# A change to a kernel

A Trainium2 kernel in Tile. Each change is traced through the code before it is run; then its result is given, and at the end why.

## The inputs

From the reference program:

~~~python
kernel_name = 'mk_prb_d1_jaxref_r8_dc11f1'
_drawn_inputs = setup_inputs
def setup_inputs(seed: int=0):
    np.random.seed(seed)
    _w = jnp.asarray
    def _L0_attn_setup():
        import jax, jax.numpy as jnp
        import numpy as np
        D_MODEL = 128
        SCALE = float(np.sqrt(D_MODEL))
        key = jax.random.key(seed)
        k1, k2, k3 = jax.random.split(key, 3)
        input_data = jax.random.normal(k1, (4, 256, D_MODEL), dtype=jnp.float32)
        qk = jax.random.normal(k2, (D_MODEL, D_MODEL), dtype=jnp.float32) / SCALE
        ov = jax.random.normal(k3, (D_MODEL, D_MODEL), dtype=jnp.float32) / SCALE
        return {'input_data': input_data, 'qk': qk, 'ov': ov}
    _L0_attn_in = _L0_attn_setup()
    def _L0_ffn_setup():
        import jax, jax.numpy as jnp
        import numpy as np
        B, S, D, F, E = (8, 128, 128, 512, 8)
        EPS = 1e-05
        key = jax.random.key(seed)
        ks = jax.random.split(key, 4)
        s = 0.02
        return {'input_features': jax.random.normal(ks[0], (B, S, D), jnp.float32), 'centroids': jax.random.normal(ks[1], (E, D), jnp.float32) * 0.1, 'ln_g': jnp.ones((E, D), jnp.float32), 'ln_b': jnp.zeros((E, D), jnp.float32), 'w1': jax.random.normal(ks[2], (E, D, F), jnp.float32) * s, 'b1': jnp.zeros((E, F), jnp.float32), 'w2': jax.random.normal(ks[3], (E, F, D), jnp.float32) * s, 'b2': jnp.zeros((E, D), jnp.float32)}
    _L0_ffn_in = _L0_ffn_setup()
    _d = {'L0_attn_input_data': _L0_attn_in['input_data'], 'L0_attn_qk': _L0_attn_in['qk'], 'L0_attn_ov': _L0_attn_in['ov'], 'L0_ffn_centroids': _L0_ffn_in['centroids'], 'L0_ffn_ln_g': _L0_ffn_in['ln_g'], 'L0_ffn_ln_b': _L0_ffn_in['ln_b'], 'L0_ffn_w1': _L0_ffn_in['w1'], 'L0_ffn_b1': _L0_ffn_in['b1'], 'L0_ffn_w2': _L0_ffn_in['w2'], 'L0_ffn_b2': _L0_ffn_in['b2']}
    _x0 = _d['L0_attn_input_data']
    _d['L0_attn_input_data'] = jax.random.normal(jax.random.fold_in(jax.random.key(seed), 1), (2, 2048, 128), dtype=_x0.dtype)
    del _x0
    return _d
def setup_inputs(seed=0):
    import zlib
    import numpy as np
    out = dict(_drawn_inputs(seed))
    spreads = {'L0_ffn_ln_g': (1.0, 0.6),
     'L0_ffn_ln_b': (0.0, 2.0),
     'L0_ffn_b1': (0.0, 0.635),
     'L0_ffn_b2': (0.0, 0.1)}
    factors = {}
    for name, (base, spread) in spreads.items():
        noise = np.random.default_rng([zlib.crc32(name.encode()), seed]).standard_normal(out[name].shape)
        drawn = base * np.exp(spread * noise) if base else spread * noise
        out[name] = jnp.asarray(drawn.astype(out[name].dtype))
    for name, factor in factors.items():
        out[name] = (out[name] * factor).astype(out[name].dtype)
    return out
~~~

## The kernel

This version passes the check below.

~~~python
from contextlib import ExitStack
import concourse.bass as bass
import concourse.tile as tile
from concourse import mybir
from concourse.masks import make_causal_mask, make_identity
from concourse._compat import with_exitstack
F32 = mybir.dt.float32
F16 = mybir.dt.float16
BF16 = mybir.dt.bfloat16
I32 = mybir.dt.int32
AF = mybir.ActivationFunctionType
ALU = mybir.AluOpType
AX = mybir.AxisListType
EPS = 1e-5
EXPONENT = 0x7F800000
@with_exitstack
def kernel_body(
    ctx: ExitStack,
    tc: tile.TileContext,
    x: bass.AP,
    qk: bass.AP,
    ov: bass.AP,
    centroids: bass.AP,
    ln_g: bass.AP,
    ln_b: bass.AP,
    w1: bass.AP,
    b1: bass.AP,
    w2: bass.AP,
    b2: bass.AP,
    out: bass.AP,
):
    nc = tc.nc
    B, S, D = x.shape
    E, _, F = w1.shape
    P = 128
    GT = 4
    G = GT * P
    NG = B * S // G
    GB = S // G
    NT = B * S // P
    NTOK = B * S
    NFC = F // P
    NDYN = NT - 1
    NTILE = E + NDYN
    W = 4 * F
    assert D == P and S % G == 0 and F == 512 and S <= 2048 and E == 8 and NT == 32
    XS = 1.0
    X2S = 1.0
    PS = 1.0
    const = ctx.enter_context(tc.tile_pool(name="const", bufs=1))
    whole = ctx.enter_context(tc.tile_pool(name="whole", bufs=NG))
    two = ctx.enter_context(tc.tile_pool(name="two", bufs=2))
    big = ctx.enter_context(tc.tile_pool(name="big", bufs=5))
    small = ctx.enter_context(tc.tile_pool(name="small", bufs=4))
    ps_mm = ctx.enter_context(tc.tile_pool(name="ps_mm", bufs=3, space=bass.MemoryType.PSUM))
    ps_sc = ctx.enter_context(tc.tile_pool(name="ps_sc", bufs=2, space=bass.MemoryType.PSUM))
    ps_o = ctx.enter_context(tc.tile_pool(name="ps_o", bufs=1, space=bass.MemoryType.PSUM))
    x2_d = nc.dram_tensor("x2_rows", (NTOK, 2 * D), F16, kind="Internal").ap()
    y_d = nc.dram_tensor("y_rows", (NTOK, D), F32, kind="Internal").ap()
    x_t = x.rearrange("b (g j p) d -> (b g) p j d", j=GT, p=P)
    out_t = out.rearrange("b (g j p) d -> (b g) p j d", j=GT, p=P)
    x2_t = x2_d.rearrange("(g j p) d -> g p j d", j=GT, p=P)
    y_t = y_d.rearrange("(g j p) d -> g p j d", j=GT, p=P)
    def flat(t):
        return t.rearrange("p a b -> p (a b)")
    def C(name, shape, dtype=F32):
        return const.tile(shape, dtype, tag=name, name=name)
    xs = [whole.tile([P, GT, D], F32, tag="x", name=f"x_{g}") for g in range(NG)]
    qk_sb = C("qk_sb", [P, D])
    cen = C("cen", [E, D])
    lnr = C("lnr", [E, 2, D])
    b1_sb = C("b1_sb", [E, F])
    b2_sb = C("b2_sb", [E, D])
    ov_sb = C("ov_sb", [P, D])
    nc.sync.dma_start(out=xs[0], in_=x_t[0])
    nc.scalar.dma_start(out=qk_sb, in_=qk)
    nc.scalar.dma_start(out=cen, in_=centroids)
    for g in range(1, NG):
        nc.sync.dma_start(out=xs[g], in_=x_t[g])
    nc.scalar.dma_start(out=lnr[:, 0, :], in_=ln_g)
    nc.scalar.dma_start(out=lnr[:, 1, :], in_=ln_b)
    nc.scalar.dma_start(out=b1_sb, in_=b1)
    nc.scalar.dma_start(out=b2_sb, in_=b2)
    nc.scalar.dma_start(out=ov_sb, in_=ov)
    raw = []
    for k in range(E // 2):
        t = big.tile([P, 8, G], F16, tag="pT", name=f"raw_{k}")
        raw.append(t.rearrange("p a b -> p (a b)").bitcast(F32).rearrange("p (e h f) -> p e h f", e=2, h=2))
    for e in range(E):
        r = raw[e // 2][:, e % 2]
        nc.sync.dma_start(out=r[:, 0, :], in_=w1[e])
        nc.sync.dma_start(
            out=r[:, 1, :].rearrange("p (c d) -> p c d", c=NFC),
            in_=w2[e].rearrange("(c p) d -> p c d", p=P),
        )
    ident = C("ident", [P, P])
    make_identity(nc, ident)
    onesf = C("onesf", [P, P])
    nc.gpsimd.memset(onesf, 1.0)
    cmask = two.tile([P, P], F32, tag="tmpc", name="cmask")
    make_causal_mask(nc, cmask, mask_val=-1.0e30)
    identb = C("identb", [P, P], BF16)
    nc.scalar.copy(identb, ident)
    cmaskb = C("cmaskb", [P, P], BF16)
    nc.scalar.copy(cmaskb, cmask)
    onesb = C("onesb", [P, P], BF16)
    nc.gpsimd.memset(onesb, 1.0)
    def iota(name, shape, pattern, base=0, mult=0, dtype=F32):
        t = C(name, shape, dtype)
        nc.gpsimd.iota(
            t, pattern, base=base, channel_multiplier=mult, allow_small_or_imprecise_dtypes=True
        )
        return t
    tri = C("tri", [P, P], BF16)
    nc.gpsimd.affine_select(
        tri, onesb, pattern=[[1, P]], compare_op=ALU.is_gt, fill=0.0, base=0, channel_multiplier=-1
    )
    before = C("before", [NT, NT, E], BF16)
    nc.gpsimd.affine_select(
        before,
        onesb[0:NT, 0:1].unsqueeze(2).to_broadcast([NT, NT, E]),
        pattern=[[1, NT], [0, E]],
        compare_op=ALU.is_gt,
        fill=0.0,
        base=0,
        channel_multiplier=-1,
    )
    rev = iota("rev", [P, NT, E], [[0, NT], [-1, E]], base=E)
    cols = iota("cols", [P, P], [[1, P]], dtype=F16)
    tilenum = iota("tilenum", [P, NTILE], [[1, NTILE]], dtype=F16)
    tok = C("tok", [P, NT], F16)
    for h, (lo, base) in enumerate(((0, -NTOK // 2), (NT // 2, 1))):
        nc.gpsimd.iota(
            tok[:, lo : lo + NT // 2],
            [[P, NT // 2]],
            base=base,
            channel_multiplier=1,
            allow_small_or_imprecise_dtypes=True,
        )
    eP = iota("eP", [P, E], [[P, E]])
    ePrev = iota("ePrev", [P, E], [[-P, E]], base=(E - 1) * P)
    dynnum = iota("dynnum", [P, NDYN], [[1, NDYN]])
    lower = C("lower", [P, E, E])
    nc.gpsimd.affine_select(
        lower,
        onesf[:, 0 : E * E].rearrange("p (a b) -> p a b", a=E),
        pattern=[[1, E], [-1, E]],
        compare_op=ALU.is_gt,
        fill=0.0,
        base=0,
        channel_multiplier=0,
    )
    rowi = iota("rowi", [96, 1], [[0, 1]], mult=1, dtype=I32)
    nc.vector.tensor_scalar(rowi, rowi, 31, None, ALU.bitwise_and)
    rowf = C("rowf", [96, 1])
    nc.vector.tensor_copy(rowf, rowi)
    def mm(name, shape=None, dtype=F32):
        return ps_mm.tile(shape or [P, G], dtype, tag="mm", name=name)
    def rsqrt_guess(dst, src):
        nc.vector.tensor_scalar(
            dst.bitcast(I32), src.bitcast(I32), 1, None, ALU.arith_shift_right
        )
        nc.vector.tensor_scalar(
            dst.bitcast(I32), dst.bitcast(I32), -1.0, float(0x5F3759DF), ALU.mult, ALU.add
        )
    def rsqrt(dst, src, n, name):
        rsqrt_guess(dst, src)
        t = small.tile([P, n], F32, tag="newton", name=f"newton_{name}")
        for _ in range(3):
            nc.vector.scalar_tensor_tensor(t, dst, -0.5, dst, ALU.mult, ALU.mult)
            nc.vector.tensor_tensor(t, t, src, ALU.mult)
            nc.vector.scalar_tensor_tensor(dst, t, 1.5, dst, ALU.add, ALU.mult)
    def pow2(dst, squares, n, factor, name):
        t = small.tile([P, n], F32, tag="pw", name=f"pw_{name}")
        rsqrt_guess(t, squares)
        nc.vector.tensor_scalar(t.bitcast(I32), t.bitcast(I32), EXPONENT, None, ALU.bitwise_and)
        nc.vector.tensor_scalar(dst, t, factor, None, ALU.mult)
    tr = mm("ps_tr0")
    nc.tensor.transpose(tr[:, 0:E], cen, ident[:E, :E])
    cT = C("cT", [P, E])
    nc.vector.tensor_copy(cT, tr[:, 0:E])
    sq = small.tile([P, 2], F32, tag="sq", name="sq")
    junk = two.tile([P, F], BF16, tag="junk", name="junk_qk")
    nc.scalar.activation(junk[:, 0:D], qk_sb, AF.Square, accum_out=sq[:, 0:1])
    nc.scalar.activation(junk[:, 0:E], cT, AF.Square, accum_out=sq[:, 1:2])
    nrm = mm("ps_nrm0")
    nc.tensor.matmul(nrm[:, 0:2], lhsT=onesf, rhs=sq, start=True, stop=True)
    sqs = small.tile([P, 2], F32, tag="sqs", name="sqs")
    nc.vector.tensor_scalar(sqs, nrm[:, 0:2], 130.0, 1e-30, ALU.mult, ALU.max)
    s_qc = C("s_qc", [P, 2])
    pow2(s_qc, sqs, 2, 1024.0, "qc")
    inv_qc = C("inv_qc", [P, 2])
    nc.vector.reciprocal(inv_qc, s_qc)
    sscale = C("sscale", [P, 1])
    nc.vector.tensor_scalar(
        sscale, inv_qc[:, 0:1], 1.0 / (XS * XS * float(D) ** 0.5), None, ALU.mult
    )
    nascale = C("nascale", [P, 1])
    nc.vector.tensor_scalar(nascale, inv_qc[:, 1:2], -1.0 / XS, None, ALU.mult)
    qks = C("qks", [P, 2, D], F16)
    nc.scalar.activation(qks[:, 0, :], qk_sb, AF.Copy, scale=s_qc[:, 0:1])
    nc.vector.scalar_tensor_tensor(
        qks[:, 1, :], qk_sb, s_qc[:, 0:1], qks[:, 0, :], ALU.mult, ALU.subtract
    )
    cTs = C("cTs", [P, 2, E], F16)
    nc.vector.tensor_scalar(cTs[:, 0, :], cT, s_qc[:, 1:2], None, ALU.mult)
    nc.vector.scalar_tensor_tensor(
        cTs[:, 1, :], cT, s_qc[:, 1:2], cTs[:, 0, :], ALU.mult, ALU.subtract
    )
    ovs = C("ovs", [P, D])
    nc.scalar.mul(ovs, ov_sb, 1.0 / (PS * XS))
    routed = [False]
    load = {"a": 0.0, "v": 0.0, "g": 0.0}
    v, xnT, qT = ([None] * NG for _ in range(3))
    aff = C("aff", [P, NT, E])
    mv = C("mv", [P, NG, GT, 2])
    rstd = C("rstd", [P, NG, 2, GT])
    def moments(g0, g1):
        for g in range(g0, g1):
            st = small.tile([P, GT, 6], F32, tag="st", name=f"st_{g}")
            for j in range(GT):
                nc.vector.bn_stats(st[:, j, :], xs[g][:, j, :])
            for j in range(GT):
                nc.vector.bn_aggr(mv[:, g, j, :], st[:, j, :])
        n = g1 - g0
        ve = small.tile([P, n, 2, GT], F32, tag="ve", name=f"ve_{g0}")
        var = mv[:, g0:g1, :, 1]
        nc.vector.tensor_scalar(ve[:, :, 0, :], var, EPS, None, ALU.add)
        nc.vector.tensor_scalar(ve[:, :, 1, :], var, 1.0 + EPS, EPS * EPS, ALU.mult, ALU.add)
        rsqrt(
            rstd[:, g0:g1].rearrange("p g h j -> p (g h j)"),
            ve.rearrange("p g h j -> p (g h j)"),
            2 * GT * n,
            g0,
        )
    def normalize(g, dst, which):
        for j in range(GT):
            nc.vector.tensor_scalar(
                dst[:, j, :],
                xs[g][:, j, :],
                mv[:, g, j, 0:1],
                rstd[:, g, which, j : j + 1],
                ALU.subtract,
                ALU.mult,
            )
    def low(dst, src, hi, n=G):
        if not routed[0] and load["g"] + 1.1 <= load["v"] + 0.6:
            nc.gpsimd.tensor_tensor(dst, src, hi, ALU.subtract)
            load["g"] += 0.08 + 1.03 * n / G
        else:
            nc.vector.tensor_tensor(dst, src, hi, ALU.subtract)
            load["v"] += 0.08 + 0.52 * n / G
    def keys(g):
        xn = two.tile([P, GT, D], F32, tag="xn", name=f"xn_{g}", bufs=3)
        normalize(g, xn, 0)
        load["v"] += 1.0
        v[g] = whole.tile([P, 2, GT, D], F16, tag="v", name=f"v_{g}")
        nc.scalar.copy(v[g][:, 0], xn)
        low(v[g][:, 1], xn, v[g][:, 0])
        xnT[g] = whole.tile([P, 2, G], F16, tag="xnT", name=f"xnT_{g}")
        nc.sync.dma_start(
            out=xnT[g].rearrange("p h (j q) -> p (h j) q", j=GT),
            in_=v[g].rearrange("p h j d -> p (h j d)"),
            transpose=True,
        )
    def affinity(g):
        pa = mm(f"ps_a_{g}", [P, GT, 2, E])
        for j in range(GT):
            nc.tensor.matmul(
                flat(pa[:, j]),
                lhsT=xnT[g][:, 0, j * P : (j + 1) * P],
                rhs=flat(cTs),
                start=True,
                stop=False,
            )
            nc.tensor.matmul(
                pa[:, j, 0, :],
                lhsT=xnT[g][:, 1, j * P : (j + 1) * P],
                rhs=cTs[:, 0, :],
                start=False,
                stop=True,
            )
        af = aff[:, g * GT : (g + 1) * GT, :]
        nc.vector.tensor_copy(af, pa[:, :, 0, :])
        nc.vector.tensor_tensor(af, af, pa[:, :, 1, :], ALU.add)
    def rows2(g):
        xn2 = two.tile([P, GT, D], F32, tag="xn2", name=f"xn2_{g}")
        normalize(g, xn2, 1)
        load["v"] += 1.0
        x2 = two.tile([P, GT, 2, D], F16, tag="x2", name=f"x2_{g}")
        nc.scalar.copy(x2[:, :, 0, :], xn2)
        low(x2[:, :, 1, :], xn2, x2[:, :, 0, :])
        nc.sync.dma_start(out=x2_t[g], in_=x2.rearrange("p j h d -> p j (h d)"))
    def queries(g):
        pq = mm(f"ps_q_{g}")
        for i, (a, b) in enumerate(((0, 0), (0, 1), (1, 0))):
            nc.tensor.matmul(
                pq, lhsT=qks[:, a, :], rhs=xnT[g][:, b, :], start=i == 0, stop=i == 2
            )
        qT[g] = two.tile([P, 2, G], F16, tag="qT", name=f"qT_{g}")
        nc.scalar.copy(qT[g][:, 0, :], pq)
        nc.vector.tensor_tensor(qT[g][:, 1, :], pq, qT[g][:, 0, :], ALU.subtract)
    wres = C("wres", [P, E, W], F16)
    brow = C("brow", [96, F + D], BF16)
    inv_y = C("inv_y", [P, E])
    def weights():
        tr = mm("ps_tr1")
        nc.tensor.transpose(tr[:, 0:E], lnr[:, 0, :], ident[:E, :E])
        nc.tensor.transpose(tr[:, E : 2 * E], lnr[:, 1, :], ident[:E, :E])
        lnT = C("lnT", [P, 2, E])
        nc.vector.tensor_copy(lnT, tr[:, 0 : 2 * E].rearrange("p (a e) -> p a e", a=2))
        ssq = C("ssq", [P, 5, E])
        nc.vector.memset(ssq[:, 4, :], 0.0)
        for e in range(E):
            for h in range(2):
                junk = two.tile([P, F], BF16, tag="junk", name=f"junk_{e}_{h}")
                nc.scalar.activation(
                    junk,
                    raw[e // 2][:, e % 2, h, :],
                    AF.Square,
                    accum_out=ssq[:, 2 * h, e : e + 1],
                )
        g2 = small.tile([P, E], F32, tag="g2", name="g2")
        nc.vector.tensor_tensor(g2, lnT[:, 0, :], lnT[:, 0, :], ALU.mult)
        nc.vector.tensor_tensor(ssq[:, 1, :], ssq[:, 0, :], g2, ALU.mult)
        nc.vector.tensor_tensor(ssq[:, 3, :], lnT[:, 1, :], lnT[:, 1, :], ALU.mult)
        b1q = small.tile([E, 1], F32, tag="b1q", name="b1q")
        junk = two.tile([P, F], BF16, tag="junk", name="junk_b1")
        nc.scalar.activation(junk[0:E, :], b1_sb, AF.Square, accum_out=b1q)
        nc.vector.tensor_scalar(ssq[0:E, 4, :], ident[0:E, 0:E], b1q, None, ALU.mult)
        nrm = mm("ps_nrm1", [P, 5, E])
        nc.tensor.matmul(
            flat(nrm), lhsT=onesf, rhs=flat(ssq), start=True, stop=True
        )
        nr = small.tile([P, 5, E], F32, tag="nr", name="nr")
        nc.vector.tensor_copy(nr, nrm)
        bh = small.tile([P, 2, E], F32, tag="bh", name="bh")
        nc.vector.tensor_tensor(bh[:, 0, :], nr[:, 0, :], nr[:, 3, :], ALU.mult)
        nc.vector.scalar_tensor_tensor(
            bh[:, 0, :], nr[:, 1, :], 130.0, bh[:, 0, :], ALU.mult, ALU.add
        )
        nc.vector.tensor_tensor(bh[:, 0, :], bh[:, 0, :], nr[:, 4, :], ALU.add)
        nc.vector.tensor_scalar(bh[:, 0, :], bh[:, 0, :], 3.0, 1e-30, ALU.mult, ALU.max)
        nc.vector.tensor_scalar(bh[:, 1, :], nr[:, 2, :], 1e-30, None, ALU.max)
        sw = C("sw", [P, 2, E])
        pow2(flat(sw), flat(bh), 2 * E, 16384.0, "w")
        s1 = C("s1", [P, E])
        nc.vector.tensor_scalar(s1, sw[:, 0, :], 1.0 / X2S, None, ALU.mult)
        sy = C("sy", [P, E])
        nc.vector.tensor_tensor(sy, sw[:, 0, :], sw[:, 1, :], ALU.mult)
        nc.vector.reciprocal(inv_y, sy)
        gs = C("gs", [P, E])
        nc.vector.tensor_tensor(gs, lnT[:, 0, :], s1, ALU.mult)
        scol = C("scol", [E, 2])
        dia = small.tile([E, 2, E], F32, tag="dia", name="dia")
        nc.vector.tensor_tensor(dia[:, 0, :], ident[0:E, 0:E], sw[0:E, 0, :], ALU.mult)
        nc.vector.tensor_tensor(dia[:, 1, :], ident[0:E, 0:E], sy[0:E, :], ALU.mult)
        nc.vector.tensor_reduce(scol, dia, AX.X, ALU.add)
        bm = C("bm", [P, E, E])
        nc.vector.memset(bm, 0.0)
        nc.vector.tensor_copy(flat(bm)[:, 0 : E * E : E + 1], lnT[:, 1, :])
        pb = mm("ps_b1")
        for e in range(E):
            nc.tensor.matmul(
                pb[0:E, :],
                lhsT=bm[:, e, :],
                rhs=raw[e // 2][:, e % 2, 0, :],
                start=e == 0,
                stop=e == E - 1,
            )
        rows = C("rows", [E, F + D])
        nc.vector.tensor_tensor(rows[:, 0:F], pb[0:E, :], b1_sb, ALU.add)
        nc.vector.tensor_scalar(rows[:, 0:F], rows[:, 0:F], scol[:, 0:1], None, ALU.mult)
        nc.vector.tensor_scalar(rows[:, F : F + D], b2_sb, scol[:, 1:2], None, ALU.mult)
        nc.gpsimd.memset(brow, 0.0)
        for k in range(3):
            part = brow[32 * k : 32 * k + E, :]
            nc.vector.tensor_copy(part, rows)
            if k < 2:
                nc.vector.tensor_tensor(rows, rows, part, ALU.subtract)
        yield
        for e in range(E):
            r = raw[e // 2][:, e % 2]
            for h, sc in ((0, gs[:, e : e + 1]), (1, sw[:, 1, e : e + 1])):
                hi = wres[:, e, 2 * h * F : (2 * h + 1) * F]
                lo = wres[:, e, (2 * h + 1) * F : (2 * h + 2) * F]
                if h == 0:
                    nc.scalar.activation(hi, r[:, h, :], AF.Copy, scale=sc)
                    nc.vector.scalar_tensor_tensor(lo, r[:, h, :], sc, hi, ALU.mult, ALU.subtract)
                else:
                    nc.scalar.activation(r[:, h, :], r[:, h, :], AF.Copy, scale=sc)
                    nc.scalar.copy(hi, r[:, h, :])
                    nc.gpsimd.tensor_tensor(lo, r[:, h, :], hi, ALU.subtract)
    ids, sids = C("ids", [P, NTILE], I32), C("sids", [P, NTILE], I32)
    esi = C("esi", [P, NDYN], I32)
    sel = C("sel", [96, NTILE], BF16)
    alpha = C("alpha", [P, NT])
    def R(name, shape, dtype=F32):
        return const.tile(shape, dtype, tag=name, name=name)
    def route():
        mx = R("mx", [P, NT])
        nc.vector.tensor_reduce(mx, aff, AX.X, ALU.max)
        cand = R("cand", [P, NT, E])
        bc = lambda t: t.unsqueeze(2).to_broadcast([P, NT, E])
        nc.vector.tensor_tensor(cand, aff, bc(mx), ALU.is_equal)
        nc.vector.tensor_tensor(cand, cand, rev, ALU.mult)
        mc = R("mc", [P, NT])
        nc.vector.tensor_reduce(mc, cand, AX.X, ALU.max)
        oh = R("oh", [P, NT, E])
        nc.vector.tensor_tensor(oh, cand, bc(mc), ALU.is_equal)
        ohb = R("ohb", [P, NT, E], BF16)
        nc.vector.tensor_copy(ohb, oh)
        pc = mm("ps_cnt")
        for e in range(E):
            nc.tensor.matmul(
                pc[0:NT, e : e + 1], lhsT=ohb[:, :, e], rhs=onesb[:, 0:1], start=True, stop=True
            )
        cnt = R("cnt", [NT, E], BF16)
        nc.vector.tensor_copy(cnt, pc[0:NT, 0:E])
        cb = R("cb", [NT, NT, E], BF16)
        nc.vector.tensor_tensor(
            cb, before, cnt.unsqueeze(1).to_broadcast([NT, NT, E]), ALU.mult
        )
        pr = mm("ps_rank")
        nc.tensor.matmul(pr[:, 0 : NT * E], lhsT=tri, rhs=flat(ohb), start=True, stop=False)
        nc.tensor.matmul(
            pr[:, 0 : NT * E], lhsT=onesb[0:NT, :], rhs=flat(cb), start=False, stop=True
        )
        nc.tensor.matmul(
            pr[:, NT * E : NT * E + E], lhsT=onesb[0:NT, :], rhs=cnt, start=True, stop=True
        )
        ti = R("ti", [P, E], I32)
        nc.vector.tensor_scalar(
            ti, pr[:, NT * E : NT * E + E], -1.0, 0.0, ALU.add, ALU.max
        )
        nc.vector.tensor_scalar(ti, ti, 7, None, ALU.arith_shift_right)
        tv = R("tv", [P, E])
        nc.vector.tensor_copy(tv, ti)
        lo3 = R("lo3", [P, E, E])
        nc.vector.tensor_tensor(lo3, lower, tv.unsqueeze(1).to_broadcast([P, E, E]), ALU.mult)
        base = R("base", [P, E])
        nc.vector.tensor_reduce(base, lo3, AX.X, ALU.add)
        de = R("de", [P, E])
        nc.vector.scalar_tensor_tensor(de, base, float(P), ePrev, ALU.mult, ALU.add)
        rank = pr[:, 0 : NT * E].rearrange("p (t e) -> p t e", e=E)
        sl = R("sl", [P, NT, E])
        nc.vector.scalar_tensor_tensor(
            sl, rank, float(P), de.unsqueeze(1).to_broadcast([P, NT, E]), ALU.is_ge, ALU.mult
        )
        nc.vector.tensor_tensor(sl, sl, rank, ALU.add)
        nc.vector.tensor_tensor(
            sl, sl, eP.unsqueeze(1).to_broadcast([P, NT, E]), ALU.add
        )
        nc.vector.tensor_tensor(sl, sl, oh, ALU.mult)
        slot = R("slot", [P, NT])
        nc.vector.tensor_reduce(slot, sl, AX.X, ALU.add)
        sli = R("sli", [P, 3, NT], I32)
        nc.vector.tensor_copy(sli[:, 0, :], slot)
        nc.vector.tensor_scalar(sli[:, 1, :], sli[:, 0, :], P - 1, None, ALU.bitwise_and)
        nc.vector.tensor_scalar(sli[:, 2, :], sli[:, 0, :], 7, None, ALU.arith_shift_right)
        slb = R("slb", [P, 2, NT], F16)
        nc.vector.tensor_copy(slb, sli[:, 1:3, :])
        eqt = big.tile([P, NT, NTILE], F16, tag="p", name="eqt", bufs=3)
        val = big.tile([P, NT, NTILE], F16, tag="p", name="val", bufs=3)
        nc.vector.tensor_tensor(
            eqt,
            slb[:, 1, :].unsqueeze(2).to_broadcast([P, NT, NTILE]),
            tilenum.unsqueeze(1).to_broadcast([P, NT, NTILE]),
            ALU.is_equal,
        )
        nc.gpsimd.tensor_tensor(
            val, eqt, tok.unsqueeze(2).to_broadcast([P, NT, NTILE]), ALU.mult
        )
        eqr = big.tile([P, NT, P], F16, tag="pT", name="eqr")
        for k in range(4):
            ks = slice(8 * k, 8 * k + 8)
            nc.vector.tensor_tensor(
                eqr[:, ks, :],
                slb[:, 0, ks].unsqueeze(2).to_broadcast([P, 8, P]),
                cols.unsqueeze(1).to_broadcast([P, 8, P]),
                ALU.is_equal,
            )
        pi = mm("ps_ids")[:, 0:NTILE]
        for t in range(NT):
            nc.tensor.matmul(
                pi, lhsT=eqr[:, t, :], rhs=val[:, t, :], start=t == 0, stop=t == NT - 1
            )
        idf = R("idf", [P, 2, NTILE])
        nc.vector.tensor_scalar(idf[:, 0, :], pi, 0.0, -1.0, ALU.is_gt, ALU.mult)
        nc.vector.scalar_tensor_tensor(
            idf[:, 0, :], pi, float(NTOK // 2), idf[:, 0, :], ALU.add, ALU.add
        )
        nc.vector.tensor_copy(ids, idf[:, 0, :])
        nc.vector.tensor_scalar(idf[:, 1, :], pi, 0.0, 4.0 * NTOK, ALU.is_equal, ALU.mult)
        nc.vector.tensor_tensor(sids, idf[:, 0, :], idf[:, 1, :], ALU.add)
        inc = R("inc", [P, E])
        nc.vector.tensor_tensor(inc, base, tv, ALU.add)
        ge = R("ge", [P, NDYN, E])
        nc.vector.tensor_tensor(
            ge,
            dynnum.unsqueeze(2).to_broadcast([P, NDYN, E]),
            inc.unsqueeze(1).to_broadcast([P, NDYN, E]),
            ALU.is_ge,
        )
        esf = R("esf", [P, NTILE])
        nc.vector.tensor_copy(esf[:, 0:E], tilenum[:, 0:E])
        nc.vector.tensor_reduce(esf[:, E:NTILE], ge, AX.X, ALU.add)
        nc.vector.tensor_scalar(
            esf[:, E:NTILE], esf[:, E:NTILE], float(E - 1), None, ALU.min
        )
        nc.vector.tensor_copy(esi, esf[:, E:NTILE])
        nc.vector.tensor_scalar(sel, esf[0:96, :], rowf, None, ALU.is_equal)
        ex = R("ex", [P, NT])
        nc.scalar.activation(ex, mx, AF.Exp, scale=nascale)
        nc.vector.tensor_scalar(ex, ex, 1.0, None, ALU.add)
        nc.vector.reciprocal(ex, ex)
        nc.vector.tensor_tensor(
            cand, oh, inv_y.unsqueeze(1).to_broadcast([P, NT, E]), ALU.mult
        )
        nc.vector.tensor_reduce(alpha, cand, AX.X, ALU.add)
        nc.vector.tensor_tensor(alpha, alpha, ex, ALU.mult)
    xg, xT, wt, hid, yt = ({} for _ in range(5))
    def gather(u):
        xg[u] = small.tile([P, 2 * D], F16, tag="xg", name=f"xg_{u}", bufs=6)
        nc.gpsimd.indirect_dma_start(
            out=xg[u],
            out_offset=None,
            in_=x2_d,
            in_offset=bass.IndirectOffsetOnAxis(ap=ids[:, u : u + 1], axis=0),
        )
    def turn(u):
        xT[u] = small.tile([P, 2, P], F16, tag="xT", name=f"xT_{u}")
        nc.sync.dma_start(out=xT[u], in_=xg[u], transpose=True)
    def weigh(u):
        if u < E:
            wt[u] = wres[:, u, :]
        else:
            e = nc.values_load(
                esi[0:1, u - E : u - E + 1],
                engines=[mybir.EngineType.Activation],
                min_val=0,
                max_val=E - 1,
                skip_runtime_bounds_check_because="made on the chip, below 8",
            )
            wt[u] = small.tile([P, W], F16, tag="wt", name=f"wt_{u}", bufs=3)
            nc.scalar.dma_start(
                out=wt[u], in_=wres[:, bass.ds(e, 1), :].rearrange("p a b -> p (a b)")
            )
    def layer1(u):
        ph = mm(f"ps_h_{u}")
        w = wt[u]
        row = sel[:, u : u + 1].to_broadcast([96, P])
        for c in range(NFC):
            o = ph[:, c * P : (c + 1) * P]
            hi = w[:, c * P : (c + 1) * P]
            lo = w[:, F + c * P : F + (c + 1) * P]
            nc.tensor.matmul(o, lhsT=hi, rhs=xT[u][:, 0, :], start=True, stop=False)
            nc.tensor.matmul(o, lhsT=hi, rhs=xT[u][:, 1, :], start=False, stop=False)
            nc.tensor.matmul(o, lhsT=lo, rhs=xT[u][:, 0, :], start=False, stop=False)
            nc.tensor.matmul(
                o, lhsT=brow[:, c * P : (c + 1) * P], rhs=row, start=False, stop=True
            )
        hid[u] = two.tile([P, GT, 2, D], F16, tag="x2", name=f"hid_{u}").rearrange("p j h d -> p (j h d)").rearrange("p (a f) -> p a f", a=2)
        nc.scalar.activation(hid[u][:, 0, :], ph, AF.Relu)
        nc.vector.scalar_tensor_tensor(
            hid[u][:, 1, :], ph, 0.0, hid[u][:, 0, :], ALU.max, ALU.subtract
        )
    def layer2(u):
        py = mm(f"ps_y_{u}")
        w = wt[u]
        o = py[:, 0:D]
        for c in range(NFC):
            hi = hid[u][:, 0, c * P : (c + 1) * P]
            lo = hid[u][:, 1, c * P : (c + 1) * P]
            whi = w[:, 2 * F + c * D : 2 * F + (c + 1) * D]
            wlo = w[:, 3 * F + c * D : 3 * F + (c + 1) * D]
            nc.tensor.matmul(o, lhsT=hi, rhs=whi, start=c == 0, stop=False)
            nc.tensor.matmul(o, lhsT=hi, rhs=wlo, start=False, stop=False)
            nc.tensor.matmul(o, lhsT=lo, rhs=whi, start=False, stop=False)
        nc.tensor.matmul(
            o,
            lhsT=sel[:, u : u + 1].to_broadcast([96, P]),
            rhs=brow[:, F : F + D],
            start=False,
            stop=True,
        )
        yt[u] = small.tile([P, D], F32, tag="y", name=f"y_{u}")
        nc.scalar.copy(yt[u], o)
    def scatter(u):
        k = nc.gpsimd.indirect_dma_start(
            out=y_d,
            out_offset=bass.IndirectOffsetOnAxis(ap=sids[:, u : u + 1], axis=0),
            in_=yt[u],
            in_offset=None,
            bounds_check=NTOK - 1,
            oob_is_err=False,
        )
        ins = getattr(k, "ins", k)
        if u:
            tc.declare_no_dep(ins, group="scatter", reason="a token has one slot")
        tc.add_to_no_dep_group("scatter", ins)
    def residual(u):
        g, h = u // 2, u % 2
        if g < NG:
            nc.gpsimd.tensor_tensor(xs[g], xs[g], v[g][:, h], ALU.add)
    def collect(g):
        ys = two.tile([P, GT, D], F32, tag="xn", name=f"ys_{g}", bufs=3)
        nc.sync.dma_start(out=ys, in_=y_t[g])
        for j in range(GT):
            t = g * GT + j
            nc.vector.scalar_tensor_tensor(
                xs[g][:, j, :], ys[:, j, :], alpha[:, t : t + 1], xs[g][:, j, :], ALU.mult, ALU.add
            )
    pT, rden = {}, {}
    def scores(g, j):
        b0 = g // GB * GB
        nch = g - b0 + 1
        n = (g - b0) * G + (j + 1) * P
        nh = (nch + 1) // 2
        if j == 0:
            for c in range(nch):
                pT[g, c] = big.tile([P, 8, G], F16, tag="pT", name=f"pT_{g}_{c}")
            rden[g] = small.tile([P, GT], F32, tag="rden", name=f"rden_{g}")
        nm = small.tile([P, 4], F32, tag="nm", name=f"nm_{g}_{j}")
        halves = []
        for h in range(nh):
            m = min(2 * G, n - h * 2 * G)
            sc = ps_sc.tile([P, 2 * G], F32, tag="sc", name=f"ps_s_{g}_{j}_{h}")
            for k in range((m + G - 1) // G):
                wd = min(G, m - k * G)
                c = 2 * h + k
                o = sc[:, k * G : k * G + wd]
                diag = c == nch - 1
                for i, (a, b) in enumerate(((0, 0), (0, 1), (1, 0))):
                    nc.tensor.matmul(
                        o,
                        lhsT=qT[g][:, a, j * P : (j + 1) * P],
                        rhs=xnT[b0 + c][:, b, 0:wd],
                        start=i == 0,
                        stop=i == 2 and not diag,
                    )
                if diag:
                    nc.tensor.matmul(
                        sc[:, m - P : m], lhsT=identb, rhs=cmaskb, start=False, stop=True
                    )
            nc.vector.tensor_reduce(nm[:, h : h + 1], sc[:, 0:m], AX.X, ALU.max, negate=True)
            halves.append((sc, m))
            load["v"] += 0.1 + m / 960
            load["a"] += 0.4 + m / 1200
        if nh == 2:
            nc.vector.tensor_scalar(
                nm[:, 2:3], nm[:, 0:1], nm[:, 1:2], sscale[:, 0:1], ALU.min, ALU.mult
            )
        else:
            nc.vector.tensor_scalar(nm[:, 2:3], nm[:, 0:1], sscale[:, 0:1], None, ALU.mult)
        rs = small.tile([P, 2], F32, tag="rs", name=f"rs_{g}_{j}")
        for h, (sc, m) in enumerate(halves):
            p = big.tile([P, 2 * G], F32, tag="p", name=f"p_{g}_{j}_{h}", bufs=3)
            nc.scalar.activation(
                p[:, 0:m],
                sc[:, 0:m],
                AF.Exp,
                bias=nm[:, 2:3],
                scale=sscale[:, 0:1],
                accum_out=rs[:, h : h + 1],
            )
            for k in range((m + G - 1) // G):
                wd = min(G, m - k * G)
                c = 2 * h + k
                p16 = small.tile([P, 2 * G], F16, tag="p16", name=f"p16_{g}_{j}_{c}")
                nb = wd // P
                src = p[:, k * G : k * G + wd].rearrange("p (i q) -> p i q", q=P)
                both = p16[:, 0 : 2 * wd].rearrange("p (i h q) -> p i h q", h=2, q=P)
                hi, lo = both[:, :, 0, :], both[:, :, 1, :]
                if load["a"] + 0.52 <= load["v"] + 0.34:
                    nc.scalar.copy(hi, src)
                    load["a"] += 0.12 + 0.4 * wd / G
                else:
                    nc.vector.tensor_copy(hi, src)
                    load["v"] += 0.08 + 0.26 * wd / G
                low(lo, src, hi, wd)
                nc.sync.dma_start(
                    out=pT[g, c][:, 0 : 2 * nb, j * P : (j + 1) * P],
                    in_=p16[:, 0 : 2 * wd],
                    transpose=True,
                )
        if nh == 2:
            nc.vector.tensor_tensor(rs[:, 0:1], rs[:, 0:1], rs[:, 1:2], ALU.add)
        nc.vector.reciprocal(rden[g][:, j : j + 1], rs[:, 0:1])
    acc = {}
    def attend(g, c):
        b0 = g // GB * GB
        nch = g - b0 + 1
        if c == 0:
            acc[g] = ps_o.tile([P, G], F32, tag="o", name=f"ps_o_{g}")
        o = acc[g]
        for i in range(GT):
            q0 = i * P if c == nch - 1 else 0
            for k, (a, b) in enumerate(((0, 0), (0, 1), (1, 0))):
                nc.tensor.matmul(
                    o[:, q0:G],
                    lhsT=v[b0 + c][:, a, i, :],
                    rhs=pT[g, c][:, 2 * i + b, q0:G],
                    start=c == 0 and i == 0 and k == 0,
                    stop=c == nch - 1 and i == GT - 1 and k == 2,
                )
    def project(g):
        oT = flat(two.tile([P, GT, D], F32, tag="xn2", name=f"oT_{g}"))
        nc.scalar.copy(oT, acc[g])
        pz = mm(f"ps_z_{g}", [P, GT, D])
        for j in range(GT):
            nc.tensor.matmul(
                pz[:, j, :], lhsT=oT[:, j * P : (j + 1) * P], rhs=ovs, start=True, stop=True
            )
        for j in range(GT):
            nc.vector.scalar_tensor_tensor(
                xs[g][:, j, :], pz[:, j, :], rden[g][:, j : j + 1], xs[g][:, j, :], ALU.mult, ALU.add
            )
    def store(g):
        nc.sync.dma_start(out=out_t[g], in_=xs[g])
    order = list(range(GB)) + list(range(NG - 1, GB - 1, -1))
    steps = []
    prev = None
    for g in order + [None]:
        late = []
        if prev is not None:
            nch = prev % GB + 1
            late = [(1.3, lambda p=prev, c=c: attend(p, c)) for c in range(nch)]
            late.append((0.9, lambda p=prev: project(p)))
        if g is not None:
            cost = 0.65 * (g % GB + 0.6)
            for j in range(GT):
                steps.append((g, cost, lambda g=g, j=j: scores(g, j)))
                take = (len(late) + GT - 1 - j) // (GT - j)
                for cst, f in late[:take]:
                    steps.append((g, 2 * cst, f))
                late = late[take:]
        else:
            for cst, f in late:
                steps.append((None, 2 * cst, f))
        prev = g
    experts = []
    AHEAD = (5, 3, 1)
    for u in range(NTILE + 2):
        def step(u=u):
            for f, lag in (
                (gather, AHEAD[0]),
                (turn, AHEAD[1]),
                (weigh, AHEAD[2]),
                (layer1, 0),
                (layer2, -1),
                (scatter, -2),
                (residual, 0),
            ):
                for k in range(u + lag + 1) if u == 0 else (u + lag,):
                    if 0 <= k < NTILE:
                        f(k)
        experts.append(step)
    moments(0, 1)
    moments(1, 4)
    moments(4, 8)
    weights_steps = weights()
    for g in range(NG):
        keys(g)
    for g in range(NG):
        affinity(g)
    next(weights_steps)
    route()
    for g in range(NG):
        rows2(g)
    for _ in weights_steps:
        pass
    ready = set()
    start_at = 0.0
    at = 0
    total = sum(c for _, c, _ in steps)
    spent = 0.0
    LAST = 0.85
    for g, cost, f in steps:
        if g is not None and g not in ready:
            queries(g)
            ready.add(g)
        f()
        spent += cost
        if g != 0:
            if not routed[0]:
                routed[0] = True
                start_at = spent
            want = len(experts) * (spent - start_at) / (LAST * total - start_at)
            while at < len(experts) and at < want:
                experts[at]()
                at += 1
    for e in experts[at:]:
        e()
    for g in order:
        collect(g)
        store(g)
_INS = [
    "L0_attn_input_data",
    "L0_attn_qk",
    "L0_attn_ov",
    "L0_ffn_centroids",
    "L0_ffn_ln_g",
    "L0_ffn_ln_b",
    "L0_ffn_w1",
    "L0_ffn_b1",
    "L0_ffn_w2",
    "L0_ffn_b2",
]
_OUTS = [((2, 2048, 128), "float32")]
def kernel(**inputs):
    import numpy as _np
    import concourse.bacc as _bacc
    import concourse.tile as _tile
    from concourse import mybir as _mybir
    from concourse.bass_utils import run_bass_kernel_spmd as _run
    nc = _bacc.Bacc("TRN2", target_bir_lowering=False, num_devices=1)
    arrays, args = {}, []
    for name in _INS:
        a = _np.ascontiguousarray(inputs[name])
        arrays[f"in_{name}_dram"] = a
        args.append(nc.dram_tensor(f"in_{name}_dram", a.shape, _mybir.dt.from_np(a.dtype), kind="ExternalInput").ap())
    for i, (shape, dtype) in enumerate(_OUTS):
        dt = _mybir.dt.from_np(_np.dtype(dtype))
        args.append(nc.dram_tensor(f"out_{i}_dram", shape, dt, kind="ExternalOutput").ap())
    with _tile.TileContext(nc) as tc:
        kernel_body(tc, *args)
    r = _run(nc, [arrays], core_ids=[0])
    got = tuple(r.results[0][f"out_{i}_dram"] for i in range(len(_OUTS)))
    return got[0]
~~~

## The check

Each version is built for the chip and then run in the instruction-level simulator with its race detector on. The run must end, and the outputs must be finite and agree with the reference within bounds. A version can fail by a data race, a semaphore race, a deadlock, NaN or inf, wrong values, a read of memory that it has not written, or a refusal by the build. The simulator fills memory that was never written with NaN and refuses most reads of bytes that still belong to an earlier tile. Tile gives a tile its slot at its first write; tiles of one tag take their slots in the order in which the code first writes them, while other ready work may be reordered; a deadlock over slots is found when the kernel is built.

## Change 1, to the kernel above

~~~diff
--- before.py
+++ after.py
@@ -69,8 +69,7 @@
     qk_sb = C("qk_sb", [P, D])
     cen = C("cen", [E, D])
     lnr = C("lnr", [E, 2, D])
-    b1_sb = C("b1_sb", [E, F])
-    b2_sb = C("b2_sb", [E, D])
+    rows = C("rows", [E, F + D])
     ov_sb = C("ov_sb", [P, D])
     nc.sync.dma_start(out=xs[0], in_=x_t[0])
     nc.scalar.dma_start(out=qk_sb, in_=qk)
@@ -79,8 +78,8 @@
         nc.sync.dma_start(out=xs[g], in_=x_t[g])
     nc.scalar.dma_start(out=lnr[:, 0, :], in_=ln_g)
     nc.scalar.dma_start(out=lnr[:, 1, :], in_=ln_b)
-    nc.scalar.dma_start(out=b1_sb, in_=b1)
-    nc.scalar.dma_start(out=b2_sb, in_=b2)
+    nc.scalar.dma_start(out=rows[:, 0:F], in_=b1)
+    nc.scalar.dma_start(out=rows[:, F : F + D], in_=b2)
     nc.scalar.dma_start(out=ov_sb, in_=ov)
     raw = []
     for k in range(E // 2):
@@ -97,7 +96,7 @@
     make_identity(nc, ident)
     onesf = C("onesf", [P, P])
     nc.gpsimd.memset(onesf, 1.0)
-    cmask = two.tile([P, P], F32, tag="tmpc", name="cmask")
+    cmask = small.tile([P, D], F32, tag="y", name="cmask")
     make_causal_mask(nc, cmask, mask_val=-1.0e30)
     identb = C("identb", [P, P], BF16)
     nc.scalar.copy(identb, ident)
@@ -214,6 +213,7 @@
     v, xnT, qT = ([None] * NG for _ in range(3))
     aff = C("aff", [P, NT, E])
     mv = C("mv", [P, NG, GT, 2])
+    shift = C("shift", [P, NG, GT])
     rstd = C("rstd", [P, NG, 2, GT])
     def moments(g0, g1):
         for g in range(g0, g1):
@@ -232,6 +232,9 @@
             ve.rearrange("p g h j -> p (g h j)"),
             2 * GT * n,
             g0,
+        )
+        nc.vector.scalar_tensor_tensor(
+            shift[:, g0:g1, :], mv[:, g0:g1, :, 0], -1.0, rstd[:, g0:g1, 1, :], ALU.mult, ALU.mult
         )
     def normalize(g, dst, which):
         for j in range(GT):
@@ -285,8 +288,15 @@
         nc.vector.tensor_tensor(af, af, pa[:, :, 1, :], ALU.add)
     def rows2(g):
         xn2 = two.tile([P, GT, D], F32, tag="xn2", name=f"xn2_{g}")
-        normalize(g, xn2, 1)
-        load["v"] += 1.0
+        for j in range(GT):
+            nc.scalar.activation(
+                xn2[:, j, :],
+                xs[g][:, j, :],
+                AF.Identity,
+                bias=shift[:, g, j : j + 1],
+                scale=rstd[:, g, 1, j : j + 1],
+            )
+        load["a"] += 1.6
         x2 = two.tile([P, GT, 2, D], F16, tag="x2", name=f"x2_{g}")
         nc.scalar.copy(x2[:, :, 0, :], xn2)
         low(x2[:, :, 1, :], xn2, x2[:, :, 0, :])
@@ -326,7 +336,7 @@
         nc.vector.tensor_tensor(ssq[:, 3, :], lnT[:, 1, :], lnT[:, 1, :], ALU.mult)
         b1q = small.tile([E, 1], F32, tag="b1q", name="b1q")
         junk = two.tile([P, F], BF16, tag="junk", name="junk_b1")
-        nc.scalar.activation(junk[0:E, :], b1_sb, AF.Square, accum_out=b1q)
+        nc.scalar.activation(junk[0:E, :], rows[:, 0:F], AF.Square, accum_out=b1q)
         nc.vector.tensor_scalar(ssq[0:E, 4, :], ident[0:E, 0:E], b1q, None, ALU.mult)
         nrm = mm("ps_nrm1", [P, 5, E])
         nc.tensor.matmul(
@@ -368,10 +378,9 @@
                 start=e == 0,
                 stop=e == E - 1,
             )
-        rows = C("rows", [E, F + D])
-        nc.vector.tensor_tensor(rows[:, 0:F], pb[0:E, :], b1_sb, ALU.add)
+        nc.vector.tensor_tensor(rows[:, 0:F], pb[0:E, :], rows[:, 0:F], ALU.add)
         nc.vector.tensor_scalar(rows[:, 0:F], rows[:, 0:F], scol[:, 0:1], None, ALU.mult)
-        nc.vector.tensor_scalar(rows[:, F : F + D], b2_sb, scol[:, 1:2], None, ALU.mult)
+        nc.vector.tensor_scalar(rows[:, F : F + D], rows[:, F : F + D], scol[:, 1:2], None, ALU.mult)
         nc.gpsimd.memset(brow, 0.0)
         for k in range(3):
             part = brow[32 * k : 32 * k + E, :]
@@ -397,8 +406,9 @@
     alpha = C("alpha", [P, NT])
     def R(name, shape, dtype=F32):
         return const.tile(shape, dtype, tag=name, name=name)
+    mx = R("mx", [P, NT])
+    oh = R("oh", [P, NT, E])
     def route():
-        mx = R("mx", [P, NT])
         nc.vector.tensor_reduce(mx, aff, AX.X, ALU.max)
         cand = R("cand", [P, NT, E])
         bc = lambda t: t.unsqueeze(2).to_broadcast([P, NT, E])
@@ -406,11 +416,10 @@
         nc.vector.tensor_tensor(cand, cand, rev, ALU.mult)
         mc = R("mc", [P, NT])
         nc.vector.tensor_reduce(mc, cand, AX.X, ALU.max)
-        oh = R("oh", [P, NT, E])
         nc.vector.tensor_tensor(oh, cand, bc(mc), ALU.is_equal)
         ohb = R("ohb", [P, NT, E], BF16)
         nc.vector.tensor_copy(ohb, oh)
-        pc = mm("ps_cnt")
+        pc = ps_o.tile([P, G], F32, tag="o", name="ps_cnt")
         for e in range(E):
             nc.tensor.matmul(
                 pc[0:NT, e : e + 1], lhsT=ohb[:, :, e], rhs=onesb[:, 0:1], start=True, stop=True
@@ -421,7 +430,7 @@
         nc.vector.tensor_tensor(
             cb, before, cnt.unsqueeze(1).to_broadcast([NT, NT, E]), ALU.mult
         )
-        pr = mm("ps_rank")
+        pr = ps_o.tile([P, G], F32, tag="o", name="ps_rank")
         nc.tensor.matmul(pr[:, 0 : NT * E], lhsT=tri, rhs=flat(ohb), start=True, stop=False)
         nc.tensor.matmul(
             pr[:, 0 : NT * E], lhsT=onesb[0:NT, :], rhs=flat(cb), start=False, stop=True
@@ -460,7 +469,9 @@
         nc.vector.tensor_scalar(sli[:, 2, :], sli[:, 0, :], 7, None, ALU.arith_shift_right)
         slb = R("slb", [P, 2, NT], F16)
         nc.vector.tensor_copy(slb, sli[:, 1:3, :])
-        eqt = big.tile([P, NT, NTILE], F16, tag="p", name="eqt", bufs=3)
+        eqt = small.tile([P, W], F16, tag="wt", name="eqt", bufs=3)[:, 0 : NT * NTILE].rearrange(
+            "p (t u) -> p t u", u=NTILE
+        )
         val = big.tile([P, NT, NTILE], F16, tag="p", name="val", bufs=3)
         nc.vector.tensor_tensor(
             eqt,
@@ -471,19 +482,21 @@
         nc.gpsimd.tensor_tensor(
             val, eqt, tok.unsqueeze(2).to_broadcast([P, NT, NTILE]), ALU.mult
         )
-        eqr = big.tile([P, NT, P], F16, tag="pT", name="eqr")
-        for k in range(4):
-            ks = slice(8 * k, 8 * k + 8)
+        HT = NT // 2
+        eqr = []
+        for k in range(2):
+            t = small.tile([P, W], F16, tag="wt", name=f"eqr_{k}", bufs=3)
+            eqr.append(t.rearrange("p (t q) -> p t q", q=P))
             nc.vector.tensor_tensor(
-                eqr[:, ks, :],
-                slb[:, 0, ks].unsqueeze(2).to_broadcast([P, 8, P]),
-                cols.unsqueeze(1).to_broadcast([P, 8, P]),
+                eqr[k],
+                slb[:, 0, k * HT : (k + 1) * HT].unsqueeze(2).to_broadcast([P, HT, P]),
+                cols.unsqueeze(1).to_broadcast([P, HT, P]),
                 ALU.is_equal,
             )
-        pi = mm("ps_ids")[:, 0:NTILE]
+        pi = ps_o.tile([P, G], F32, tag="o", name="ps_ids")[:, 0:NTILE]
         for t in range(NT):
             nc.tensor.matmul(
-                pi, lhsT=eqr[:, t, :], rhs=val[:, t, :], start=t == 0, stop=t == NT - 1
+                pi, lhsT=eqr[t // HT][:, t % HT, :], rhs=val[:, t, :], start=t == 0, stop=t == NT - 1
             )
         idf = R("idf", [P, 2, NTILE])
         nc.vector.tensor_scalar(idf[:, 0, :], pi, 0.0, -1.0, ALU.is_gt, ALU.mult)
@@ -510,14 +523,16 @@
         )
         nc.vector.tensor_copy(esi, esf[:, E:NTILE])
         nc.vector.tensor_scalar(sel, esf[0:96, :], rowf, None, ALU.is_equal)
+    def gains():
         ex = R("ex", [P, NT])
         nc.scalar.activation(ex, mx, AF.Exp, scale=nascale)
         nc.vector.tensor_scalar(ex, ex, 1.0, None, ALU.add)
         nc.vector.reciprocal(ex, ex)
+        gain = R("cand", [P, NT, E])
         nc.vector.tensor_tensor(
-            cand, oh, inv_y.unsqueeze(1).to_broadcast([P, NT, E]), ALU.mult
-        )
-        nc.vector.tensor_reduce(alpha, cand, AX.X, ALU.add)
+            gain, oh, inv_y.unsqueeze(1).to_broadcast([P, NT, E]), ALU.mult
+        )
+        nc.vector.tensor_reduce(alpha, gain, AX.X, ALU.add)
         nc.vector.tensor_tensor(alpha, alpha, ex, ALU.mult)
     xg, xT, wt, hid, yt = ({} for _ in range(5))
     def gather(u):
@@ -729,7 +744,7 @@
             late.append((0.9, lambda p=prev: project(p)))
         if g is not None:
             cost = 0.65 * (g % GB + 0.6)
-            for j in range(GT):
+            for j in range(2 if g == 0 else 0, GT):
                 steps.append((g, cost, lambda g=g, j=j: scores(g, j)))
                 take = (len(late) + GT - 1 - j) // (GT - j)
                 for cst, f in late[:take]:
@@ -764,13 +779,17 @@
         keys(g)
     for g in range(NG):
         affinity(g)
+    queries(0)
+    scores(0, 0)
+    scores(0, 1)
+    route()
     next(weights_steps)
-    route()
     for g in range(NG):
         rows2(g)
     for _ in weights_steps:
         pass
-    ready = set()
+    gains()
+    ready = {0}
     start_at = 0.0
     at = 0
     total = sum(c for _, c, _ in steps)
~~~

### Trace

1. The hunks, in order.
   - `b1_sb`, `b2_sb` give way to one const tile `rows` [8, 640]; two scalar-queue DMAs fill its halves.
   - `cmask` moves from pool `two` tag "tmpc" to pool `small` tag "y" (4 slots).
   - New const `shift` [128, 8, 4], written at the end of `moments`.
   - `rows2` normalises on ScalarE with `AF.Identity`, `bias=shift`, `scale=rstd`.
   - The bias math reads and writes `rows` in place.
   - `mx` and `oh` are made outside `route`.
   - `ps_cnt`, `ps_rank`, `ps_ids` move from tag "mm" to tag "o" (1 bank).
   - `eqt` and two half `eqr` tiles move to tag "wt" (3 slots).
   - The `alpha` lines move to `gains()`, which reuses tag "cand".
   - `steps` drops `scores(0, 0)` and `scores(0, 1)`. These and `queries(0)` now run before `route()`, which runs before `next(weights_steps)`; `ready` starts as {0}.

2. Is every byte of `rows` written before use? Columns 0:512 come from `in_=b1`, 512:640 from `in_=b2`; 512 + 128 = 640, partitions 0..7. The first reader is `AF.Square` over `rows[:, 0:F]` with `accum_out=b1q`, traced before the overwrite `tensor_tensor(rows[:, 0:F], pb[0:E, :], rows[:, 0:F], ALU.add)`, so `b1q` sees the raw b1. The in-place add uses identical patterns and has only one PSUM input, which the Trainium skill's PSUM page allows for VectorE. No use of the old names remains, since the square, the add and the b2 scaling were all of them.

3. Does `cmask` fit "y"? [128, 128] F32 is 512 bytes, the same as `yt`. It is the first tile of the tag, is read once by `nc.scalar.copy(cmaskb, cmask)`, and its slot is next needed by the fourth tile after y_0, long after.

4. Is `shift` right? For `moments(0, 1)`, `mv[:, 0:1, :, 0]` is [128, 1, 4], `rstd[:, 0:1, 1, :]` is [128, 1, 4], and the output has the same shape. For `moments(4, 8)` all are [128, 4, 4]. The value is (mean × -1) × rstd. It follows `rsqrt`, which writes `rstd` in the same call. Groups 0, 1..3 and 4..7 cover all eight.

5. Does the ScalarE form match the old one? The Trainium skill's ScalarE page gives `func(scale * in + bias)`, with scale and bias allowed as [128, 1] per-partition operands. Then x·rstd − mean·rstd equals (x − mean)·rstd, up to fp32 rounding. Input, output and both pointers are F32 in SBUF. `xn2[:, j, :]` for j = 0..3 fills the whole tile before `nc.scalar.copy`. Same-engine read-after-write needs a semaphore, which Tile emits. The affinity path still uses `normalize(g, xn, 0)`, so routing decisions do not move.

6. Do the early scores have all inputs? `queries(0)` needs `qks` and `xnT[0]`, both traced earlier. `scores(0, 0)` has nch = 1, n = 128, nh = 1; `scores(0, 1)` has n = 256. They read `cmaskb`, `identb`, `sscale`, all made earlier, and `pT`, `rden` are defined above the call. The j == 0 branch makes `pT[0, 0]` and `rden[0]`; j = 2, 3 remain in `steps` and reuse those keys. `range(2 if g == 0 else 0, GT)` repeats nothing. For g = 0 `prev` is None, so no late work is lost with the dropped trips.

7. Can tag "pT" (5 slots) lock? `raw_0`..`raw_3` hold four and `pT_0_0` takes the fifth, held until `attend(0, 0)`. If `eqr` still wanted a "pT" slot in `route`, a long wait would follow, but `eqr` is now under "wt". The next "pT" writes are `pT_1_0` and `pT_1_1` in `scores(1, 0)`, after `for _ in weights_steps: pass` has traced the last raw reads. Those reads depend on `rows2` at most by queue order, and on no later pT tile. No cycle forms.

8. Tag "wt": `eqt` needs 32 × 39 = 1248 of 2048 elements. Each half `eqr` is 16 × 128 = 2048 elements, exactly W. Three tiles fill three slots with no wait among them. Trip t = 0 reads `eqr[0][:, 0]`, t = 15 reads `eqr[0][:, 15]`, t = 16 reads `eqr[1][:, 0]`, t = 31 reads `eqr[1][:, 15]`. `wt_8` reuses the slot of `eqt` after the GpSimd product; later ones wait for the `ps_ids` matmuls, already traced.

9. Tag "p" (3 slots): `p_0_0_0`, `p_0_1_0`, `val`. Each earlier `p` is released by its copy and `low`, none of which waits on `route`.

10. Tag "o", one bank: `ps_cnt` is last read by the copy to `cnt`; `ps_rank` is first written afterwards, by matmuls independent of any open reader. Its last read is `tensor_tensor(sl, sl, rank, ALU.add)`, before `slot`, on which `ps_ids` depends anyway. `ps_ids` is last read by the `sids` inputs (`idf`), before `acc[0]` in the g = 1 steps. Could `start=True` for the last 8 columns of `ps_rank` harm the first group? That group has already stopped, and `first_mm` clears bits, not data. Columns reach 264, inside 512.

11. `gains` reads `mx`, `oh` and `inv_y`. The first two come from `route`; `inv_y` comes from the first half of the weights generator, which now follows `route`, while `gains()` follows both. What in `route` still needs weights? `sel`, `esi`, `ids` come from `aff` and constants alone, so nothing. The second tile of tag "cand" has the same shape; the old one is last read by the `mc` reduce. `alpha` is written before `collect`.

12. Space: `b1_sb`, `b2_sb` and the "tmpc" slots leave, while `shift` adds 128 bytes, so SBUF shrinks. PSUM stays at 3 + 4 + 1 = 8 banks.

13. Weighing: the riskiest new placement is `pT_0_0` in the last "pT" slot while all raw tiles are live; it closes because `eqr` left that tag and the raw readers are traced before `scores(1, 0)`. The single "o" slot closes by reads traced before each next first write. No fault was found, so the forecast is a pass.

Verdict before the run: it passes the check (chance of passing: 90 in 100).

### Result

The version passed the check.

## Why change 1 passed

A near version read memory that it had not written, or went out of bounds:

~~~text
RuntimeError: Attempt to read data for sbuf tensor inv_y_209 (id: 59) accessed memory that's uninitialized
~~~

From that version to this one:

~~~diff
--- before.py
+++ after.py
@@ -407,6 +407,7 @@
     def R(name, shape, dtype=F32):
         return const.tile(shape, dtype, tag=name, name=name)
+    mx = R("mx", [P, NT])
+    oh = R("oh", [P, NT, E])
     def route():
-        mx = R("mx", [P, NT])
         nc.vector.tensor_reduce(mx, aff, AX.X, ALU.max)
         cand = R("cand", [P, NT, E])
@@ -416,5 +417,4 @@
         mc = R("mc", [P, NT])
         nc.vector.tensor_reduce(mc, cand, AX.X, ALU.max)
-        oh = R("oh", [P, NT, E])
         nc.vector.tensor_tensor(oh, cand, bc(mc), ALU.is_equal)
         ohb = R("ohb", [P, NT, E], BF16)
@@ -524,12 +524,14 @@
         nc.vector.tensor_copy(esi, esf[:, E:NTILE])
         nc.vector.tensor_scalar(sel, esf[0:96, :], rowf, None, ALU.is_equal)
+    def gains():
         ex = R("ex", [P, NT])
         nc.scalar.activation(ex, mx, AF.Exp, scale=nascale)
         nc.vector.tensor_scalar(ex, ex, 1.0, None, ALU.add)
         nc.vector.reciprocal(ex, ex)
+        gain = R("cand", [P, NT, E])
         nc.vector.tensor_tensor(
-            cand, oh, inv_y.unsqueeze(1).to_broadcast([P, NT, E]), ALU.mult
-        )
-        nc.vector.tensor_reduce(alpha, cand, AX.X, ALU.add)
+            gain, oh, inv_y.unsqueeze(1).to_broadcast([P, NT, E]), ALU.mult
+        )
+        nc.vector.tensor_reduce(alpha, gain, AX.X, ALU.add)
         nc.vector.tensor_tensor(alpha, alpha, ex, ALU.mult)
     xg, xT, wt, hid, yt = ({} for _ in range(5))
@@ -787,4 +789,5 @@
     for _ in weights_steps:
         pass
+    gains()
     ready = {0}
     start_at = 0.0
~~~

The riskiest move is the new order: `route()` is now called before `next(weights_steps)`. `inv_y` is allocated early by `C("inv_y", [P, E])` but has one writer, `nc.vector.reciprocal(inv_y, sy)`, in the first half of `weights()`, ahead of its `yield`. A read of `inv_y` inside `route()` would therefore be traced before that write, and Tile orders accesses by the order in which the code writes them, so no dependency on the later write could arise.

The passing version takes the read out: `gain, oh, inv_y.unsqueeze(1)...` stands in `gains()`, called after `for _ in weights_steps: pass`. `mx` and `oh` are made outside `route()`, so `gains()` can see them, and `R("cand", ...)` makes a fresh tile of the same shape.

The near version differs in exactly these lines: its `route()` still held the `cand, oh, inv_y...` product and no `gains()` existed. Its message names the tile, `inv_y_209`, as read while uninitialized. The rule comes from the message and the check: a version can fail by a read of memory that it has not written, as this read of `inv_y` did. In the kernel before the change the same read in `route()` was safe because `next(weights_steps)` stood before `route()`.

On a chip. No chip run of this version is shown, and a pass in the simulator leaves that open.

The trace in hindsight. Step 11 decided it: `inv_y` "comes from the first half of the weights generator", while "`gains()` follows both".

Step 3 is false in "the fourth tile after y_0": `cmask` is the first "y" tile of four slots, so y_0, y_1 and y_2 take the other three and y_3, the fourth `yt`, reuses its slot. The conclusion stands, since `cmaskb` is copied far earlier.

Step 11 is false in saying that the old "cand" tile "is last read by the `mc` reduce": `nc.vector.tensor_tensor(oh, cand, bc(mc), ALU.is_equal)` reads it after that. The conclusion stands, since this read is also in `route()`, traced before `gains()`.

Step 9 lists "`p_0_0_0`, `p_0_1_0`, `val`", which recounts to three slots. Step 8's 1248 and 2048, step 10's 264 and step 12's eight banks recount correctly.

The pass settles that the build finds no slot deadlock in "pT", "wt" or "o".

To carry over. When a call such as `route()` is moved ahead of the generator step that fills a shared tile, check every tile it reads for a writer traced earlier, and that the reads left behind moved to after that writer.
